# A change to a kernel

A Trainium2 kernel in raw Bass. Each change is traced through the code before it is run; then its result is given, and at the end why.

## The inputs

From the reference program:

~~~python
kernel_name = 'mk_macaron_d1_jaxref_r8_90f061'
~~~

The reference program's inputs, by name, type and shape:

~~~text
L0_attn_x: float32 [8, 1024, 128]
L0_attn_W_in: float32 [128, 772]
L0_attn_conv_w: float32 [512, 4]
L0_attn_conv_b: float32 [512]
L0_attn_dt_bias: float32 [4]
L0_attn_A_log: float32 [4]
L0_attn_D: float32 [4]
L0_attn_norm_w: float32 [256]
L0_attn_W_out: float32 [256, 128]
L0_ffn_router_w: float32 [8, 128]
L0_ffn_w_gate: float32 [8, 128, 256]
L0_ffn_w_up: float32 [8, 128, 256]
L0_ffn_w_down: float32 [8, 256, 128]
~~~

## The kernel

This version passes the check below. Parts that the changes do not touch are left out, as marked.

~~~python
import concourse.bass as bass
from concourse import mybir
from contextlib import ExitStack
P = 128
D = 128
BATCH, SEQ = 8, 1024
N = BATCH * SEQ
TILES = N // P
E = 8
H = 256
WROW = 4 * H + 2 * D
DOWN = 4 * H
LN_EPS = 1e-5
INNER = 2 * D
HEADS, HD = 4, 64
STATE = 128
# ... lines 17 to 20 left out
CT = SEQ // P
FLOOR = -110.0
# ... lines 23 to 31 left out
AX = mybir.AxisListType
# ... lines 33 to 53 left out
class Chain:
    def __init__(self, eng, sem, base=0):
        self.eng, self.sem, self.base, self.n = eng, sem, base, 0
    def __call__(self, ins):
        ins.then_inc(self.sem, 1)
        self.n += 1
        self.eng.wait_ge(self.sem, self.base + self.n)
def bc(ap, shape):
    return ap.broadcast_to(shape)
def need(eng, sem, count):
    if count > 0:
        eng.wait_ge(sem, count)
def build(nc, io, out):
    ctx = ExitStack()
    with ctx:
        def sb(name, shape, dt=fp32):
            return ctx.enter_context(nc.sbuf_tensor(name, shape, dt))
        def sem(name):
            return ctx.enter_context(nc.semaphore(name))
# ... lines 73 to 78 left out
        x_sb = sb("x_sb", [P, TILES, D])
        xn_sb = sb("xn_sb", [P, TILES, D])
        ident = sb("ident", [P, P])
# ... lines 82 to 88 stand in the diff
        thresh = sb("thresh", [P, MOST])
        tile_no = sb("tile_no", [P, 2 * (MOST + SPARE)])
        zeros = sb("zeros", [P, 4 * D])
        rw_sb = sb("rw_sb", [D, E])
        wc = [sb("wc_high", [D, CONV_K, CONV], f32r), sb("wc_low", [D, CONV_K, CONV], f32r)]
        wz = [sb("wz_high", [D, ZW], f32r), sb("wz_low", [D, ZW], f32r)]
        conv_b = sb("conv_b", [P, CH])
        w_out = sb("w_out", [P, 2, D])
# ... lines 97 to 102 stand in the diff
        w_dram = nc.dram_tensor("w_split", (E * P, WROW), fp32, kind="Internal").ap()
        xd_dram = [nc.dram_tensor(f"x_dispatched{h}", ((2 * (n + SPARE) - 1) * P, D), fp32, kind="Internal").ap()
                   for h, n in enumerate(X_HOMES)]
# ... lines 106 to 110 left out
        def guess(c, r, v):
            c(nc.vector.tensor_scalar(r.bitcast(i32), v.bitcast(i32), -0.5, float(0x5F3759DF), ALU.mult, ALU.add))
        def refine(c, r, v, tmp, times):
            for _ in range(times):
                c(nc.vector.tensor_tensor(tmp, r, r, ALU.mult))
                c(nc.vector.scalar_tensor_tensor(out=tmp, in0=tmp, scalar=-0.5, in1=v, op0=ALU.mult, op1=ALU.mult))
                c(nc.vector.scalar_tensor_tensor(out=r, in0=tmp, scalar=1.5, in1=r, op0=ALU.add, op1=ALU.mult))
        class Norms:
# ... lines 119 to 123 left out
            def __init__(self):
                self.st = sb("ln_stats", [P, CT, 6])
                self.mv = sb("ln_moments", [P, CT, 2])
                self.var = sb("ln_var", [P, CT])
                self.tmp = sb("ln_newton", [P, CT])
                self.rstd = sb("ln_rstd", [P, CT])
                self.shift = sb("ln_shift", [P, CT])
                self.more = sb("ln_rstd_and_one", [P, CT])
# ... lines 132 to 159 left out
            def plus(self, act, b, h, more=None, shift=None):
                more = self.more[:] if more is None else more
# ... lines 162 to 168 left out
        class Turned:
# ... lines 170 to 183 left out
            def high(self, act, b, h, ps):
                act.wait_ge(self.s_tr, 2 * b + h + 1)
                nc.scalar.activation(self.xT[0][:, 4 + 512 * h:516 + 512 * h], ps, ACT.Copy).then_inc(self.s_xh, 1)
            def low(self, dve, b, h, ps):
                dve.wait_ge(self.s_xh, 2 * b + h + 1)
                cols = slice(4 + 512 * h, 516 + 512 * h)
                nc.vector.tensor_tensor(self.xT[1][:, cols], ps, self.xT[0][:, cols].bitcast(fp32),
                                        ALU.subtract).then_inc(self.s_xl, 1)
        turned = Turned()
        class MixerWeights:
            STEPS = CONV_K + 2
            def __init__(self, tb):
                self.w_in = tb("w_in", [D, ZW + CONV])
                self.cw = tb("conv_w_rows", [D, CONV_K, CONV])
                self.scaled = tb("w_scaled", [D, CONV])
# ... lines 199 to 210 left out
            def load_a(self, act):
                act.dma_start(neg_a[:], io["A_log"].partition_broadcast(P)).then_inc(self.s_a_in, 16)
            def start(self, dve):
                self.c = Chain(dve, self.s_chain)
                dve.wait_ge(self.s_in, 16 * 7)
            def split(self, high, low, of):
                self.c(nc.vector.tensor_copy(high, of))
                self.c(nc.vector.tensor_tensor(low, of, high.bitcast(fp32), ALU.subtract))
            def dve(self, dve, step):
                c = self.c
                if step < CONV_K:
                    c(nc.vector.tensor_tensor(self.scaled[:], self.w_in[:, INNER:INNER + CONV], self.cw[:, step, :], ALU.mult))
                    self.split(wc[0][:, step, :], wc[1][:, step, :], self.scaled[:])
                elif step == CONV_K:
                    for to, of in ((slice(0, INNER), slice(0, INNER)), (slice(INNER, ZW), slice(INNER + CONV, ZW + CONV))):
                        self.split(wz[0][:, to], wz[1][:, to], self.w_in[:, of])
# ... lines 227 to 232 stand in the diff
            def exp_a(self, act):
                act.wait_ge(self.s_al, 1)
                nc.scalar.activation(neg_a[:], neg_a[:], ACT.Exp).then_inc(self.s_a, 1)
            def negate_a(self, dve, c):
                dve.wait_ge(self.s_a, 1)
                c(nc.vector.tensor_scalar(neg_a[:], neg_a[:], -1.0, None, ALU.mult))
        class Setup:
# ... lines 240 to 259 left out
            def fill(self, eng, part):
                home, first, end = self.FILLS[part]
                eng.wait_ge(self.s_zero, 1)
                at = first * P
                for n, r in (((end - first) // 4 * 4, 4), ((end - first) % 4, (end - first) % 4)):
                    if n:
                        to = xd_dram[home][at:at + n * P, :].rearrange("(j p r) d -> p j (r d)", p=P, r=r)
                        eng.dma_start(to, bc(zeros[:, 0:r * D].unsqueeze(1), list(to.shape))).then_inc(self.s_fill[part], 16)
                        at += n * P
            def wait_filled(self, eng, part):
                _, first, end = self.FILLS[part]
                eng.wait_ge(self.s_fill[part], 16 * (((end - first) // 4 > 0) + ((end - first) % 4 > 0)))
            def high(self, act, e):
                act.wait_ge(self.s_raw[e // 2], 96)
                w = w_res[:, e, :]
                nc.scalar.activation(w[:, 0:2 * H], w[:, 2 * H:4 * H].bitcast(fp32), ACT.Copy).then_inc(self.s_high, 1)
            def low(self, dve, e):
                dve.wait_ge(self.s_high, e + 1)
                w = w_res[:, e, :]
                nc.vector.tensor_tensor(w[:, 2 * H:4 * H], w[:, 2 * H:4 * H].bitcast(fp32), w[:, 0:2 * H].bitcast(fp32),
                                        ALU.subtract).then_inc(self.s_split, 1)
# ... lines 281 to 283 left out
            def pool(self, pool):
                c = Chain(pool, sem("constants_chain"))
                nc.gpsimd.memset(zeros[:], 0.0).then_inc(self.s_zero, 1)
                nc.gpsimd.memset(ones[:], 1.0)
                nc.gpsimd.memset(ones_bf[:], 1.0)
                nc.gpsimd.memset(ident[:], 0.0)
                c(nc.gpsimd.memset(earlier8[:], 1.0))
                up = dict(pattern=[[1, P]], base=0, channel_multiplier=-1, fill=0.0)
                down = dict(pattern=[[-1, P]], base=0, channel_multiplier=1)
# ... lines 293 to 299 stand in the diff
                                          (tile_no, [[1, 2 * (MOST + SPARE)]], 0)):
                    last = nc.gpsimd.iota(to[:], pattern=pattern, base=base, channel_multiplier=0,
                                          allow_small_or_imprecise_dtypes=True)
                c(last)
                pool.sem_inc(self.s_const, 1)
        gate = sb("gate", [P, 2, TILES])
        gsum = sb("gate_sum", [P, TILES])
        row = [sb("row1", [P, TILES], i32), sb("row2", [P, TILES], i32)]
        expert_of = sb("expert_of", [P, 2 * max(PAIRS1, PAIRS2)], i32)
        cleared = sb("cleared", [P, 1])
# ... lines 310 to 318 left out
        class Combine:
# ... lines 320 to 322 left out
            def __init__(self, tb, layer, groups):
                self.shift = TILES * layer
# ... lines 325 to 340 left out
            def dve(self, dve, t):
# ... lines 342 to 344 left out
                nc.vector.scalar_tensor_tensor(out=x_sb[:, t, :], in0=y[0][:], scalar=gate[:, 0, t:t + 1],
                                               in1=x_sb[:, t, :], op0=ALU.mult, op1=ALU.add).then_inc(self.s_one, 1)
                dve.wait_ge(self.s_one, n + 1)
                nc.vector.scalar_tensor_tensor(out=x_sb[:, t, :], in0=y[1][:], scalar=gate[:, 1, t:t + 1],
                                               in1=x_sb[:, t, :], op0=ALU.mult, op1=ALU.add).then_inc(self.s_both, 1)
        class Router:
# ... lines 351 to 417 left out
            def norm(self, act, k, part, first):
                act.wait_ge(self.s_ms, part + 1)
# ... lines 420 to 432 left out
            def xT_copy(self, act, k, ps):
                need(act, self.s_lg, k - 3)
                act.wait_ge(self.s_tr, k + 1)
                nc.scalar.activation(self.xT[k % 4][:], ps, ACT.Copy).then_inc(self.s_xT, 1)
# ... lines 437 to 531 left out
            def exponential(self, act, groups):
                tiles = slice(groups[0].first, groups[-1].end)
                act.wait_ge(self.s_selb, groups[-1].index + 1)
                nc.scalar.activation(gate[:, :, tiles], self.best[:, :, tiles], ACT.Exp, scale=-1.0).then_inc(self.s_gt, 1)
# ... lines 536 to 568 left out
        class Experts:
            def __init__(self, tag, tb, groups, router, two_banks, first_rows=None):
# ... lines 571 to 587 left out
                self.s_sg = sem(f"{tag}_silu")
# ... lines 589 to 638 left out
            def gate_up(self, pe, i):
# ... lines 640 to 642 left out
                for u in range(self.live(i)):
                    w = self.weights(i, u)
                    to = b_gu[i % 2][:, u * 512:(u + 1) * 512]
                    high, low = self.xh[i % 3][:, u * P:(u + 1) * P], self.xl[i % 3][:, u * P:(u + 1) * P]
# ... lines 647 to 658 left out
            def down(self, pe, i):
# ... lines 660 to 669 left out
            def silu(self, act, i):
# ... lines 671 to 673 left out
                nc.scalar.activation(self.sg[i % 2][:, 0:n, :], b_gu[i % 2][:].rearrange("p (u f) -> p u f", u=2)[:, 0:n, 0:H],
                                     ACT.Silu).then_inc(self.s_sg, 1)
# ... lines 676 to 681 left out
            def x_high(self, act, i):
# ... lines 683 to 685 left out
                nc.scalar.activation(self.xh[i % 3][:, 0:n], b_x[:, 0:n], ACT.Copy).then_inc(self.s_xh, 1)
            def hidden(self, dve, i):
                dve.wait_ge(self.s_sg, i + 1)
# ... lines 689 to 744 left out
        class LastRows:
# ... lines 746 to 751 left out
            def factors(self, dve, ch, r):
                rows, route = slice(CT, 2 * CT), slice(0, CT)
                dve.wait_ge(self.s_q2, CT * BATCH)
                ch(nc.vector.tensor_scalar(r.var[:, rows], self.ssq[:], 1.0 / INNER, LN_EPS, ALU.mult, ALU.add))
                ch(nc.vector.tensor_scalar(r.newton[:, rows], self.ssq2[:], 1.0 / D, None, ALU.mult))
                for j in range(CT):
                    nc.vector.bn_aggr(r.mv[:, j, :], r.st[:, j, :])
                ch(nc.vector.scalar_tensor_tensor(out=r.var[:, rows], in0=r.var[:, rows], scalar=LN_EPS, in1=r.newton[:, rows],
                                                  op0=ALU.mult, op1=ALU.add))
                ch(nc.vector.tensor_scalar(r.var[:, route], r.mv[:, route, 1], LN_EPS, None, ALU.add))
                rsqrt(ch, r.rstd[:, 0:2 * CT], r.var[:, 0:2 * CT], r.newton[:, 0:2 * CT])
                r.shifts(dve, route)
            def finish(self, dve, r):
                dve.wait_ge(norms.s_plus, 2 * BATCH)
                for c in range(CT):
                    t = TILES - CT + c
                    last = nc.vector.scalar_tensor_tensor(out=x_sb[:, t, :], in0=self.ob[:, c, :], scalar=r.rstd[:, CT + c:CT + c + 1],
                                                          in1=x_sb[:, t, :], op0=ALU.mult, op1=ALU.add)
                last.then_inc(self.s_x2, 1)
                dve.wait_ge(self.s_x2, BATCH)
        def mixer(tmp, r, s_w2, setup, first_rows, kept, stored, gates1):
            def tb(name, shape, dt=fp32):
                return tmp.enter_context(nc.sbuf_tensor(name, shape, dt))
            fetched_later = [g for g in LAYER1 if g.first >= SOON]
            combine = Combine(tb, 0, LAYER1)
            xTb = turned.xT
            side = [shared[:, s * SIDE:(s + 1) * SIDE].bitcast(fp32) for s in range(2)]
# ... lines 779 to 793 stand in the diff
            xsd = [tb(f"x_skip{i}", [P, HEADS, HD]) for i in range(2)]
            state = tb("state", [STATE, HEADS, HD])
            y = [tb(f"y{i}", [P, HEADS, HD]) for i in range(2)]
            junk = tb("squares", [P, INNER])
            junk2 = tb("squares2", [P, D])
            yT = tb("yT", [P, INNER])
# ... lines 800 to 808 left out
            stmp = tb("state_decayed", [STATE, HEADS, HD])
            b_acc, b_z, b_seg, b_g, b_tok, b_y, b_up = banks[0:2], banks[2], banks[3], banks[4], banks[5], banks[6], banks[7]
# ... lines 811 to 815 left out
            s_si = sem("m_silu")
            s_sz = sem("m_silu_z")
# ... lines 818 to 829 stand in the diff
            s_x1 = sem("m_x_dt")
            s_xw = sem("m_x_end")
# ... lines 832 to 841 left out
            B = BATCH
# ... lines 843 to 852 left out
            FREE = TILES - 2 * CT + 5
            def turned_y(t):
                return b_up[:, INNER:] if t < FREE else b_acc[t % 2][:, 0:INNER]
# ... lines 856 to 864 left out
            with nc.Block(no_gpsimd_drain=True) as block:
                @block.gpsimd
                def _(pool):
                    def skip(t):
                        pool.wait_ge(s_tc, t + 1)
                        if t >= 2:
# ... lines 871 to 884 stand in the diff
                            r.scatter(pool, GROUP_OF[n // CT], n)
                @block.sync
                def _(sp):
                    setup.fill(sp, 4)
                    setup.fill(sp, 5)
                    def weights(e):
                        sp.dma_start(w_res[:, e, :].bitcast(fp32), w_dram[e * P:(e + 1) * P, :]).then_inc(s_w2, 16)
                    sp.wait_ge(s_mid, TILES - CT)
                    sp.wait_ge(s_y, TILES - CT)
# ... lines 894 to 896 left out
                    for e, read in ((4, s_tk), (5, s_tk), (6, s_g), (7, s_mid)):
                        sp.wait_ge(read, TILES)
                        weights(e)
                @block.tensor
                def _(pe):
# ... lines 902 to 934 left out
                            pe.wait_ge(s_q2, used[1])
                    g_read = [None]
# ... lines 937 to 942 stand in the diff
                        cs = cT[b % 2]
# ... lines 944 to 964 stand in the diff
                                g_bank_free(pe)
                                r.counts(pe, g, b_g[:, 0:g.tiles * E], b_g[:, 384:384 + E])
                                g_read[0] = (r.s_cread, g.index + 1)
                    def mid(t):
                        b, c = divmod(t, CT)
# ... lines 970 to 975 left out
                        if c:
                            pe.matmul(b_y[:, INNER:], cT[b % 2][3][:, c * P:(c + 1) * P],
                                      state[:].rearrange("p h d -> p (h d)"), start=True, stop=True)
                        pe.wait_ge(s_mm, t + 1)
                        for h in range(HEADS):
                            pe.matmul(b_y[:, h * HD:(h + 1) * HD], mm[i][:, h, :], xdt[i][:, h, :], start=True, stop=True)
                        pe.wait_ge(s_xw, t + 1)
                        pe.matmul(b_up[:, 0:INNER], tok[i][:, INNER:INNER + STATE], xw[i][:].rearrange("p h d -> p (h d)"),
                                  start=True, stop=True).then_inc(s_mid, 1)
                    def turn_y(t):
# ... lines 986 to 988 left out
                        else:
                            pe.wait_ge(s_ce, 8 * B)
                            pe.wait_ge(s_yc, t - 1)
                        for k in range(2):
                            last = pe.transpose(turned_y(t)[:, k * P:(k + 1) * P],
                                                y[t % 2][:].rearrange("p h d -> p (h d)")[:, k * P:(k + 1) * P], ident[:])
# ... lines 995 to 1004 left out
                    for g in range(8):
                        conv(0, g)
# ... lines 1007 to 1013 stand in the diff
                        b, c = divmod(t, CT)
                        more = b + 1 < B
                        if t + 1 < TILES:
                            front(t + 1)
                        if c == 5 and b + 2 < B:
                            turn(b + 2)
                        convs = [(b + ahead, g) for ahead, g in CONVS[c] if b + ahead < B and (ahead, g) != EARLY]
# ... lines 1021 to 1027 left out
                        if more and c < ZSTEPS:
# ... lines 1029 to 1036 left out
                        if more and c < ZSTEPS:
# ... lines 1038 to 1046 left out
                        for q in range(ROUTED):
                            h = since(t, q, TURN)
                            if h in (0, 1):
# ... lines 1050 to 1052 left out
                                g_read[0] = (r.s_xT, KS * q + 2 * h + 2)
                    turn_y(TILES - 1)
                    project(TILES - 1)
                @block.scalar
                def _(act):
                    def x_high(b):
                        for h in range(2):
                            act.wait_ge(s_z, CT * b)
                            act.wait_ge(s_cv, 8 * b)
                            turned.high(act, b, h, b_acc[h][:])
# ... lines 1063 to 1070 left out
                    def z_copy(b, c):
                        act.wait_ge(s_z, CT * b + c + 1)
                        nc.scalar.activation(zr[b % 2][:, c, :], b_z[:, 0:ZW], ACT.Copy).then_inc(s_zc, 1)
                    def silus(b):
# ... lines 1075 to 1078 left out
                            last = nc.scalar.activation(cT[b % 2][k][:], cT[b % 2][k][:], ACT.Silu)
                        last.then_inc(s_si, 1)
                        nc.scalar.activation(zr[b % 2][:, :, 0:INNER], zr[b % 2][:, :, 0:INNER], ACT.Silu).then_inc(s_sz, 1)
# ... lines 1082 to 1095 stand in the diff
                        act.wait_ge(s_tk, t + 1)
                        if t >= 2:
                            act.wait_ge(s_mid, t - 1)
                            act.wait_ge(s_xd, t - 1)
                        n = INNER + STATE
                        nc.scalar.activation(tok[i][:, 0:n], b_tok[:, 0:n], ACT.Copy).then_inc(s_tc, 1)
                        if c == 0:
                            if b >= 2:
# ... lines 1104 to 1109 stand in the diff
                        act.wait_ge(s_yt, t + 1)
                        if t >= 1:
                            act.wait_ge(s_o, t)
                        nc.scalar.activation(yT[:], turned_y(t), ACT.Copy).then_inc(s_yc, 1)
# ... lines 1114 to 1119 left out
                    def out_copy(t):
                        b, c = divmod(t, CT)
                        act.wait_ge(s_o, t + 1)
                        nc.scalar.activation(ob[b % 2][:, c, :], b_z[:, 0:D], ACT.Copy)
# ... lines 1124 to 1133 left out
                        if g in (4, 5):
                            act.wait_ge(norms.s_factors, 2)
                            norms.act(act, 1, g - 4)
# ... lines 1137 to 1144 stand in the diff
                    for h in range(2):
                        norms.plus(act, 1, h)
                    conv_copy(1, 2)
                    for t in range(TILES):
                        b, c = divmod(t, CT)
# ... lines 1150 to 1161 stand in the diff
                            z_copy(b + 1, 2 * c)
                        for ahead, g in CONVS[c]:
                            if b + ahead < B:
                                conv_copy(b + ahead, g)
                        if more and c == 5:
# ... lines 1167 to 1169 left out
                        if more and c < ZSTEPS:
                            z_copy(b + 1, 2 * c + 1)
                        for q in range(ROUTED):
                            h = since(t, q, TURN)
                            if h in (0, 1):
                                act.wait_ge(r.s_tr, KS * q + 2 * h + 2)
                                for n in range(2):
                                    r.xT_copy(act, KS * q + 2 * h + n, b_g[:, n * 2 * P:(n + 1) * 2 * P])
                            half = since(t, q, NORM)
                            if half in (0, 1):
# ... lines 1180 to 1187 stand in the diff
                        if b + 2 < B and c in (6, 7):
                            norms.plus(act, b + 2, c - 6, rstd_one[:], shift2[:, 0:CT])
                    y_copy(TILES - 1)
                    out_copy(TILES - 1)
                @block.vector
                def _(dve):
                    ch = Chain(dve, norms.s_chain, norms.chained)
                    rc = Chain(dve, r.s_ch)
                    def residual(t):
# ... lines 1197 to 1199 left out
                        norms.stats(ch, t)
                    def x_low(b):
                        for h in range(2):
                            turned.low(dve, b, h, b_acc[h][:])
                    def dt_raw(b):
# ... lines 1205 to 1207 left out
                        ch(nc.vector.tensor_tensor(d[:], z[:, :, INNER:], bc(dt_bias[:].unsqueeze(1), [P, CT, HEADS]), ALU.add))
                        ch(nc.vector.tensor_scalar(e3[:], d[:], -1.0, None, ALU.mult))
                        nc.vector.tensor_tensor(e1[:], d[:], e3[:], ALU.max).then_inc(s_d0, 1)
                    def dt_end(b):
                        d = dt[b % 2]
                        dve.wait_ge(s_d1, b + 1)
                        ch(nc.vector.tensor_scalar(e3[:], e2[:], 2.0, None, ALU.add))
                        ch(nc.vector.reciprocal(e3[:], e3[:]))
                        ch(nc.vector.tensor_tensor(e2[:], e2[:], e3[:], ALU.mult))
                        ch(nc.vector.tensor_tensor(e1[:], e2[:], e2[:], ALU.mult))
                        ch(nc.vector.tensor_scalar(e3[:], e1[:], 2.0 / 15, None, ALU.mult))
                        for n in (13, 11, 9, 7, 5, 3):
# ... lines 1220 to 1235 stand in the diff
                        hd = [P, HEADS, HD]
# ... lines 1237 to 1244 stand in the diff
                    def after_mid(t):
                        b, c = divmod(t, CT)
                        i = t % 2
                        hd = [P, HEADS, HD]
                        up = b_up[:, 0:INNER].rearrange("p (h d) -> p h d", d=HD)
                        yd, yo = (b_y[:, n * INNER:(n + 1) * INNER].rearrange("p (h d) -> p h d", d=HD) for n in range(2))
                        if c:
                            ch(nc.vector.tensor_tensor(stmp[:], state[:], bc(exs[b % 2][:, 1, c, :].unsqueeze(2), hd), ALU.mult))
                        dve.wait_ge(s_mid, t + 1)
                        if c:
                            nc.vector.tensor_tensor(state[:], stmp[:], up, ALU.add).then_inc(s_st, 1)
# ... lines 1256 to 1261 left out
                        if c:
                            ch(nc.vector.tensor_tensor(y[i][:], yo, bc(exs[b % 2][:, 0, c, :].unsqueeze(2), hd), ALU.mult))
                            ch(nc.vector.tensor_tensor(y[i][:], y[i][:], xsd[i][:], ALU.add))
                            nc.vector.tensor_tensor(y[i][:], y[i][:], yd, ALU.add).then_inc(s_yd, 1)
                        else:
                            nc.vector.tensor_tensor(y[i][:], xsd[i][:], yd, ALU.add).then_inc(s_yd, 1)
                        dve.wait_ge(s_yd, t + 1)
                        dve.wait_ge(s_sz, b + 1)
                        nc.vector.tensor_tensor(y[i][:], y[i][:], zr[b % 2][:, c, 0:INNER].rearrange("p (h d) -> p h d", d=HD),
# ... lines 1271 to 1290 left out
                    def factors(b):
                        low, high = (0 if b else CT), (2 * CT if b < 2 else 3 * CT)
# ... lines 1293 to 1299 left out
                        if b < B:
                            nc.vector.scalar_tensor_tensor(out=shift2[:, 0:high - CT], in0=mv2[:, 0:high - CT, 0], scalar=-1.0,
                                                           in1=rstd3[:, CT:high], op0=ALU.mult, op1=ALU.mult).then_inc(s_fac, 1)
# ... lines 1303 to 1320 left out
                    for t in range(TILES):
# ... lines 1322 to 1326 left out
                        if b + 2 < B and c == 5:
# ... lines 1328 to 1332 left out
                        for q in range(ROUTED):
# ... lines 1334 to 1338 left out
                            if since(t, q, COUNTS) == 0:
                                r.needs(dve, rc, g, b_g[:, 384:384 + E])
                                r.bases(dve, rc, g, b_g[:, 0:g.tiles * E])
# ... lines 1342 to 1347 left out
                        if t + AHEAD < TILES:
# ... lines 1349 to 1351 left out
                        for q in range(ROUTED):
                            if q in LAST_OF and since(t, q, CHOOSE) == 0:
                                r.choose(dve, rc, LAST_OF[q], 1)
# ... lines 1355 to 1361 stand in the diff
                                if since(t, q, STATS[n]) == 0:
                                    at = CT * q + 4 * n
                                    r.stats(dve, rc, range(at, at + 4), CT * q)
                    r.chained = rc.n
                    norms.chained += ch.n
# ... lines 1367 to 1378 left out
        class Placing:
            def __init__(self, r, g, part_first, taken, chosen, stages):
                self.r, self.g, self.part_first, self.taken, self.chosen = r, g, part_first, taken, chosen
                self.stages = stages
                self.bases_read = chosen + stages[BASES]
                self.rows_known = chosen + stages[ROWS2]
                self.known = chosen + stages[TABLE]
            def pe(self, pe, i):
                if i == self.chosen + self.stages[COUNT]:
# ... lines 1388 to 1440 left out
        def first_stage(tmp, mixer_weights, setup):
            def tb(name, shape, dt=fp32):
                return tmp.enter_context(nc.sbuf_tensor(f"f1_{name}", shape, dt))
# ... lines 1444 to 1469 left out
            with nc.Block(no_gpsimd_drain=True) as block:
                @block.sync
                def _(sp):
                    setup.load_x(sp, 0)
                    sp.dma_start(rw_sb[:], io["router_wT"]).then_inc(setup.s_rw, 16)
# ... lines 1475 to 1491 left out
                    sp.wait_ge(setup.s_wst, 16 * E)
                @block.gpsimd
                def _(pool):
                    setup.pool(pool)
                    for g in LAYER1:
                        setup.wait_filled(pool, g.index)
# ... lines 1498 to 1508 left out
                def _(pe):
                    pe.wait_ge(setup.s_const, 1)
                    pe.wait_ge(setup.s_rw, 16)
# ... lines 1512 to 1526 left out
                    for i in range(-3, PAIRS1 + 2):
                        if i == 0:
                            pe.wait_ge(setup.s_split, E)
# ... lines 1530 to 1573 left out
                def _(dve):
                    c = Chain(dve, r.s_ch)
                    ln_chain = Chain(dve, norms.s_chain)
                    def stats(g, at=0):
                        for b in range(g.first // CT, (g.end + CT - 1) // CT):
                            dve.wait_ge(setup.s_x[b], 16)
# ... lines 1580 to 1598 left out
                    dve.wait_ge(setup.s_const, 1)
# ... lines 1600 to 1611 left out
                    for i in range(-3, PAIRS1 + 2):
# ... lines 1613 to 1615 left out
                        if i in STATS:
                            at = late.first + 4 * (i - STATS[0])
                            dve.wait_ge(setup.s_x[at // CT], 16)
# ... lines 1619 to 1652 left out
        def last_stage(tmp, r, s_w2, setup, first_rows, last_rows):
# ... lines 1654 to 1678 left out
            with nc.Block(no_gpsimd_drain=True) as block:
                @block.sync
                def _(sp):
# ... lines 1682 to 1696 left out
                    sp.wait_ge(s_out, 16 * TILES // 2)
                @block.gpsimd
                def _(pool):
                    for part in (4, 5):
                        setup.wait_filled(pool, part)
# ... lines 1702 to 1750 left out
        setup = Setup()
# ... lines 1752 to 1785 left out
~~~

## The check

Each version is built for the chip and then run in the instruction-level simulator with its race detector on. The run must end, and the outputs must be finite and agree with the reference within bounds. A version can fail by a data race, a semaphore race, a deadlock, NaN or inf, wrong values, a read of memory that it has not written, or a refusal by the build. The simulator fills memory that was never written with NaN and refuses most reads of bytes that still belong to an earlier tile. The race detector takes semaphore waits and drains, with what follows from them, as order. Queue order serves between TensorE's matmuls and transposes, except in the row-tile case below; on another engine it does not order a compute instruction's write after an earlier compute instruction's read, whatever the distance. It also counts as data races, when nothing orders them, two engines on one PSUM bank and 32-partition quadrant, reads included; two matmuls from different row tiles of one tiling mode into one bank and quadrant; and two Pool instructions in which different Q7 cores both read or both write the same 16 partitions, the cores being counted from each operand's start partition. A wait on an engine's compute instruction covers its earlier compute instructions. Most reads of SBUF or PSUM bytes last written under another tensor's name are refused, padding included.

## Change 1, to the kernel above

~~~diff
--- before.py
+++ after.py
@@ -82,7 +82,7 @@
         before_bf = sb("before_bf", [P, P], bf16)
         ones_bf = sb("ones_bf", [P, P], bf16)
         upto = sb("upto", [P, P])
-        after = sb("after", [P, P])
+        not_after = sb("not_after", [P, P], bf16)
         ones = sb("ones", [P, P])
         rank8 = sb("rank8", [P, E])
         earlier8 = sb("earlier8", [P, E, E])
@@ -97,6 +97,9 @@
         dt_bias = sb("dt_bias", [P, HEADS])
         neg_a = sb("neg_a", [P, HEADS])
         d_skip = sb("d_skip", [P, HEADS])
+        part = sb("part", [P, 4])
+        head_of = sb("head_of", [P, HEADS])
+        chunk_of = sb("chunk_of", [P, CT])
         SIDE = CH * SEQ + CT * ZW
         shared = sb("shared", [P, 2 * SIDE], f32r)
         w_res = shared[:, 0:E * WROW].rearrange("p (e f) -> p e f", e=E)
@@ -227,6 +230,23 @@
                 else:
                     for k in range(2):
                         c(nc.vector.tensor_scalar(w_out[:, k, :], w_out[:, k, :], self.norm_w[:, k:k + 1], None, ALU.mult))
+                    self.parts()
+            def parts(self):
+                c = self.c
+                c(nc.vector.tensor_scalar(not_after[:], ident[:], -32768.0, None, ALU.mult))
+                low, same = self.scaled[:, 0:32], self.scaled[:, 32:64]
+                c(nc.vector.tensor_tensor(low, ident[:, 32:64], ident[:, 96:128], ALU.add))
+                c(nc.vector.tensor_tensor(same, ident[:, 0:32], ident[:, 64:96], ALU.add))
+                c(nc.vector.tensor_reduce(part[:, 0:1], same, AX.X, ALU.add))
+                c(nc.vector.tensor_reduce(part[:, 1:2], low, AX.X, ALU.add))
+                c(nc.vector.tensor_tensor(same, same, low, ALU.add))
+                c(nc.vector.tensor_reduce(part[:, 3:4], ident[:, 0:P // 2], AX.X, ALU.add))
+                c(nc.vector.tensor_reduce(part[:, 2:3], ident[:, P // 2:], AX.X, ALU.add))
+                c(nc.vector.tensor_tensor(part[:, 0:1], part[:, 0:1], part[:, 1:2], ALU.subtract))
+                c(nc.vector.tensor_reduce(head_of[:], same.rearrange("p (c h) -> p h c", h=HEADS), AX.X, ALU.add))
+                c(nc.vector.tensor_reduce(chunk_of[:], same.rearrange("p (c h) -> p c h", h=HEADS), AX.X, ALU.add))
+                c(nc.vector.tensor_tensor(same[:, 0:1], part[:, 3:4], part[:, 2:3], ALU.subtract))
+                c(nc.vector.tensor_scalar(chunk_of[:], chunk_of[:], same[:, 0:1], None, ALU.mult))
             def clamp_a(self, dve):
                 dve.wait_ge(self.s_a_in, 16)
                 nc.vector.tensor_scalar(neg_a[:], neg_a[:], 88.0, None, ALU.min).then_inc(self.s_al, 1)
@@ -293,7 +313,6 @@
                 nc.gpsimd.affine_select(out=ident[:], in_=ident[:], compare_op=ALU.not_equal, fill=1.0, **down)
                 nc.gpsimd.affine_select(out=before_bf[:], in_=ones_bf[:], compare_op=ALU.is_gt, **up)
                 nc.gpsimd.affine_select(out=upto[:], in_=ones[:], compare_op=ALU.is_ge, **up)
-                nc.gpsimd.affine_select(out=after[:], in_=ones[:], compare_op=ALU.is_gt, fill=0.0, **down)
                 nc.gpsimd.affine_select(out=earlier8[:], in_=earlier8[:], compare_op=ALU.is_gt,
                                         pattern=[[1, E], [-1, E]], base=0, channel_multiplier=0, fill=0.0)
                 for to, pattern, base in ((rank8, [[-1, E]], E), (thresh, [[P, MOST]], 0),
@@ -779,15 +798,16 @@
             cT = [[side[s][:, k * SEQ:(k + 1) * SEQ] for k in range(CH)] for s in range(2)]
             zr = [side[s][:, CH * SEQ:].rearrange("p (c w) -> p c w", w=ZW) for s in range(2)]
             dt = [tb(f"dt{s}", [P, CT, HEADS]) for s in range(2)]
-            da = [tb(f"da{s}", [P, CT, HEADS]) for s in range(2)]
+            da = tb("da", [P, 4, CT, HEADS])
+            sums_high, sums, sums_left, sums_right = (zeros[:, n * P:(n + 1) * P] for n in range(4))
+            chosen = tb("sums_chosen", [P, CT, P], f32r)
+            by_head = tb("sums_by_head", [P, HEADS, P], f32r)
             e1 = tb("softplus_e", [P, CT, HEADS])
             e2 = tb("softplus_s", [P, CT, HEADS])
             e3 = tb("softplus_q", [P, CT, HEADS])
             tok = [tb(f"tok{i}", [P, INNER + STATE]) for i in range(2)]
             exs = [tb(f"chunk_decay{i}", [P, 2, CT, HEADS]) for i in range(2)]
-            dam = [tb(f"da_masked{i}", [P, HEADS, P]) for i in range(2)]
             seg = [tb(f"decay{i}", [P, HEADS, P]) for i in range(2)]
-            gm = tb("g_masked", [P, P])
             mm = [tb(f"mix{i}", [P, HEADS, P]) for i in range(2)]
             xdt = [tb(f"x_dt{i}", [P, HEADS, HD]) for i in range(2)]
             xw = [tb(f"x_end{i}", [P, HEADS, HD]) for i in range(2)]
@@ -818,12 +838,14 @@
             s_d0 = sem("m_dt_raw")
             s_d1 = sem("m_dt_exp")
             s_da = sem("m_da")
-            s_dm = sem("m_da_masked")
+            s_cum = sem("m_sums")
+            s_hc = sem("m_sums_copied")
+            s_rl = sem("m_sums_laid_out")
+            s_lay = sem("m_sums_chain")
             s_xd = sem("m_x_skip")
             s_tk = sem("m_tokens_turned")
             s_tc = sem("m_tokens_copied")
             s_g = sem("m_g")
-            s_gm = sem("m_g_masked")
             s_sg = sem("m_segments")
             s_eg = sem("m_decays")
             s_mm = sem("m_mix")
@@ -871,14 +893,29 @@
                             pool.wait_ge(s_y, t - 1)
                         nc.gpsimd.tensor_tensor(xsd[t % 2][:], tok[t % 2][:, 0:INNER].rearrange("p (h d) -> p h d", d=HD),
                                                 bc(d_skip[:].unsqueeze(2), [P, HEADS, HD]), ALU.mult).then_inc(s_xd, 1)
+                    laid = Chain(pool, s_lay)
+                    def lay_out(b):
+                        pool.wait_ge(s_hc, b + 1)
+                        laid(nc.gpsimd.tensor_scalar(sums_high, sums_high, part[:, 0:1], None, ALU.mult))
+                        laid(nc.gpsimd.tensor_tensor(sums, sums, sums_high, ALU.add))
+                        nc.gpsimd.tensor_scalar(sums_left, sums, part[:, 2:3], part[:, 3:4], ALU.mult, ALU.add)
+                        laid(nc.gpsimd.tensor_scalar(sums_right, sums, part[:, 3:4], part[:, 2:3], ALU.mult, ALU.add))
+                        pool.wait_ge(s_sg, CT * b)
+                        nc.gpsimd.tensor_tensor(chosen[:], bc(sums_left.unsqueeze(1), [P, CT, P]),
+                                                bc(chunk_of[:].unsqueeze(2), [P, CT, P]), ALU.mult)
+                        nc.gpsimd.tensor_tensor(by_head[:], bc(sums_right.unsqueeze(1), [P, HEADS, P]),
+                                                bc(head_of[:].unsqueeze(2), [P, HEADS, P]), ALU.mult).then_inc(s_rl, 1)
                     stored.wait_stored(pool, PAIRS1)
                     for t in range(SOON, AHEAD + 2):
                         pool.wait_ge(s_ce, t - SOON + 1)
                         combine.pool(pool, t)
+                    lay_out(0)
                     skip(0)
                     for t in range(TILES):
                         if t + 1 < TILES:
                             skip(t + 1)
+                        if t % CT == 6 and t // CT + 1 < B:
+                            lay_out(t // CT + 1)
                         if t + AHEAD + 2 < TILES:
                             combine.pool(pool, t + AHEAD + 2)
                         for n in sends(t):
@@ -937,6 +974,10 @@
                     def g_bank_free(pe):
                         if g_read[0]:
                             pe.wait_ge(*g_read[0])
+                    def running_sums(b):
+                        pe.wait_ge(s_da, b + 1)
+                        pe.matmul(b_tok[:, INNER + STATE:], da[:].rearrange("p k c h -> p (k c h)"), upto[:], start=True, stop=True
+                                  ).then_inc(s_cum, 1)
                     def front(t):
                         b, c = divmod(t, CT)
                         cols = slice(c * P, (c + 1) * P)
@@ -944,21 +985,23 @@
                         pe.wait_ge(s_si, b + 1)
                         if t >= 1:
                             pe.wait_ge(s_eg, t)
-                        pe.wait_ge(s_da, b + 1)
+                        if c == CT - 1 and b + 1 < B:
+                            running_sums(b + 1)
                         for j, k in enumerate((0, 1, 2)):
                             last = pe.transpose(b_tok[:, j * P:(j + 1) * P], cs[k][:, cols], ident[:])
                         if c == 0:
-                            every = da[b % 2][:].rearrange("p c h -> p (c h)")
+                            every = da[:, 0].rearrange("p c h -> p (c h)")
                             at, n = INNER + STATE, CT * HEADS
                             pe.matmul(b_tok[:, at:at + n], upto[:], every, start=True, stop=True)
                             last = pe.matmul(b_tok[:, at + n:at + 2 * n], ones[:], every, start=True, stop=True)
                         last.then_inc(s_tk, 1)
                         g_bank_free(pe)
                         pe.matmul(b_g[:, 0:P], cs[2][:, cols], cs[3][:, cols], start=True, stop=True).then_inc(s_g, 1)
-                        g_read[0] = (s_gm, t + 1)
-                        pe.wait_ge(s_dm, t + 1)
-                        pe.matmul(b_seg[:], after[:], dam[t % 2][:].rearrange("p h i -> p (h i)"), start=True,
-                                  stop=True).then_inc(s_sg, 1)
+                        g_read[0] = (s_mm, t + 1)
+                        pe.wait_ge(s_rl, b + 1)
+                        pe.matmul(b_seg[:], chosen[:, c, :], by_head[:].rearrange("p h i -> p (h i)"), start=True, stop=False)
+                        pe.matmul(b_seg[:].rearrange("p (h i) -> p h i", h=HEADS), before_bf[:],
+                                  bc(not_after[:].unsqueeze(1), [P, HEADS, P]), start=False, stop=True).then_inc(s_sg, 1)
                     def count(t):
                         for q, g in LAST_OF.items():
                             if q < ROUTED and since(t, q, COUNTS) == 0:
@@ -1007,7 +1050,9 @@
                         zdt(0, g)
                     turn(1)
                     conv(1, 0)
+                    running_sums(0)
                     conv(1, 1)
+                    pe.wait_ge(s_hc, 1)
                     front(0)
                     conv(1, 2)
                     for t in range(TILES):
@@ -1082,14 +1127,11 @@
                     def dt_exp(b):
                         act.wait_ge(s_d0, b + 1)
                         nc.scalar.activation(e2[:], e1[:], ACT.Exp, scale=-1.0).then_inc(s_d1, 1)
-                    def mask(t):
-                        b, c = divmod(t, CT)
-                        act.wait_ge(s_da, b + 1)
-                        if t >= 2:
-                            act.wait_ge(s_sg, t - 1)
-                        for h in range(HEADS):
-                            last = nc.scalar.activation(dam[t % 2][:, h, :], upto[:], ACT.Copy, scale=da[b % 2][:, c, h:h + 1])
-                        last.then_inc(s_dm, 1)
+                    def copy_sums(b):
+                        act.wait_ge(s_cum, b + 1)
+                        need(act, s_rl, b)
+                        nc.scalar.activation(sums_high.bitcast(f32r), b_tok[:, INNER + STATE:], ACT.Copy)
+                        nc.scalar.activation(sums, b_tok[:, INNER + STATE:], ACT.Copy, scale=part[:, 1:2]).then_inc(s_hc, 1)
                     def front(t):
                         i = t % 2
                         b, c = divmod(t, CT)
@@ -1104,6 +1146,8 @@
                                 act.wait_ge(s_y, CT * (b - 1))
                             nc.scalar.activation(exs[b % 2][:].rearrange("p k c h -> p (k c h)"),
                                                  b_tok[:, n:n + 2 * CT * HEADS], ACT.Exp)
+                        if c == CT - 1 and b + 1 < B:
+                            copy_sums(b + 1)
                         act.wait_ge(s_sg, t + 1)
                         nc.scalar.activation(seg[i][:].rearrange("p h i -> p (h i)"), b_seg[:], ACT.Exp).then_inc(s_eg, 1)
                     def y_copy(t):
@@ -1137,8 +1181,9 @@
                     x_high(1)
                     dt_exp(0)
                     silus(0)
-                    mask(0)
-                    mask(1)
+                    for fill in (4, 5):
+                        setup.wait_filled(act, fill)
+                    copy_sums(0)
                     conv_copy(1, 0)
                     conv_copy(1, 1)
                     front(0)
@@ -1150,12 +1195,12 @@
                         more = b + 1 < B
                         if t + 1 < TILES:
                             front(t + 1)
+                        if more and c == 4:
+                            dt_exp(b + 1)
                         if c == 5:
                             y_copy(t - 1)
                             if b + 2 < B:
                                 x_high(b + 2)
-                        if t + 2 < TILES:
-                            mask(t + 2)
                         if t >= 1 and c != 5:
                             y_copy(t - 1)
                         if more and c < ZSTEPS:
@@ -1180,8 +1225,6 @@
                                 act.wait_ge(s_fac, q + 3)
                                 for n in (2 * half, 2 * half + 1):
                                     r.normed(act, KS * q + n, CT * q, rstd3[:, 2 * CT:], shift2[:, CT:])
-                        if more and c == 4:
-                            dt_exp(b + 1)
                         if b + 2 < B and c in (3, 4):
                             act.wait_ge(s_fac, b + 1)
                             norms.act(act, b + 2, c - 3, rstd3[:, CT:2 * CT], shift2[:, 0:CT])
@@ -1220,16 +1263,14 @@
                             ch(nc.vector.scalar_tensor_tensor(out=e3[:], in0=e3[:], scalar=2.0 / n, in1=e1[:], op0=ALU.add, op1=ALU.mult))
                         ch(nc.vector.scalar_tensor_tensor(out=e3[:], in0=e3[:], scalar=2.0, in1=e2[:], op0=ALU.add, op1=ALU.mult))
                         ch(nc.vector.scalar_tensor_tensor(out=d[:], in0=d[:], scalar=0.0, in1=e3[:], op0=ALU.max, op1=ALU.add))
-                        ch(nc.vector.tensor_tensor(da[b % 2][:], d[:], bc(neg_a[:].unsqueeze(1), [P, CT, HEADS]), ALU.mult))
-                        nc.vector.tensor_scalar(da[b % 2][:], da[b % 2][:], FLOOR, None, ALU.max).then_inc(s_da, 1)
+                        ch(nc.vector.tensor_tensor(e3[:], d[:], bc(neg_a[:].unsqueeze(1), [P, CT, HEADS]), ALU.mult))
+                        nc.vector.tensor_scalar(da[:].rearrange("p k c h -> p k (c h)"),
+                                                bc(e3[:].rearrange("p c h -> p (c h)").unsqueeze(1), [P, 4, CT * HEADS]), FLOOR, None,
+                                                ALU.max).then_inc(s_da, 1)
                         dve.wait_ge(s_da, b + 1)
                     def mix(t):
                         b, c = divmod(t, CT)
                         i = t % 2
-                        dve.wait_ge(s_g, t + 1)
-                        if t >= 1:
-                            dve.wait_ge(s_mm, t)
-                        nc.vector.tensor_tensor(gm[:], b_g[:, 0:P], upto[:], ALU.mult).then_inc(s_gm, 1)
                         dve.wait_ge(s_tc, t + 1)
                         if t >= 2:
                             dve.wait_ge(s_mid, t - 1)
@@ -1237,8 +1278,8 @@
                         nc.vector.tensor_tensor(xdt[i][:], tok[i][:, 0:INNER].rearrange("p (h d) -> p h d", d=HD),
                                                 bc(dt[b % 2][:, c, :].unsqueeze(2), hd), ALU.mult).then_inc(s_x1, 1)
                         dve.wait_ge(s_eg, t + 1)
-                        dve.wait_ge(s_gm, t + 1)
-                        nc.vector.tensor_tensor(mm[i][:], seg[i][:], bc(gm[:].unsqueeze(1), [P, HEADS, P]), ALU.mult
+                        dve.wait_ge(s_g, t + 1)
+                        nc.vector.tensor_tensor(mm[i][:], seg[i][:], bc(b_g[:, 0:P].unsqueeze(1), [P, HEADS, P]), ALU.mult
                                                 ).then_inc(s_mm, 1)
                         dve.wait_ge(s_x1, t + 1)
                         nc.vector.tensor_tensor(xw[i][:], xdt[i][:], bc(seg[i][:, :, P - 1:P], hd), ALU.mult).then_inc(s_xw, 1)
@@ -1355,7 +1396,7 @@
                                 r.select(dve, rc, LAST_OF[q])
                             if since(t, q, LOGITS) == 0:
                                 r.take(dve, CT * q, CT, GROUP_OF[q].first, b_g[:, 0:CT * E], q)
-                        if b + 1 < B and c == 5:
+                        if b + 1 < B and c == 4:
                             dt_end(b + 1)
                         for q in range(ROUTED):
                             for n in range(2):
~~~

### Trace

1. The diff in order.
 - Setup tensors: `after` is dropped. `not_after` (bf16), `part`, `head_of` and `chunk_of` are added.
 - `MixerWeights.parts` fills these on VectorE, with `self.scaled` as scratch.
 - The `affine_select` for `after` is removed.
 - Mixer tensors: `da` becomes one `[P,4,CT,HEADS]`. `zeros` is cut into four `[P,128]` sums. `chosen` and `by_head` (f32r) are added; `dam` and `gm` are dropped.
 - Semaphores: `s_cum`, `s_hc`, `s_rl`, `s_lay` in; `s_dm`, `s_gm` out.
 - Pool: `lay_out`. PE: `running_sums` into `b_tok[:,384:512]`, a new `b_seg` pair, and the `g_read` target. ACT: `copy_sums`, `dt_exp` moved earlier. DVE: `da` written four times over, `mix` reads `b_g` directly, `dt_end` at c == 4.

2. Are the selectors right? `low` is a one at p%32 for quadrants 1 and 3, `same` for quadrants 0 and 2. `part0` ends as +1 on quadrants 0,2 and -1 on 1,3; `part1` is 1 on 1,3; `part3` is 1 for p<64 and `part2` for p>=64. After adding, `same` is a one at p%32, so `head_of[p,h]` tests p%4 and `chunk_of[p,c]` tests (p%32)//4. The last scaling gives `chunk_of` +1 below 64 and -1 above. Each instruction is chained, so the scratch overwrite `same[:, 0:1]` follows its readers. All operands start at partition 0, so no quadrant mismatch arises. `ident` is ready because `dve.wait_ge(setup.s_const, 1)` precedes the loop at `range(-3, PAIRS1 + 2)`; the call site of the steps is left out.

3. Is the arithmetic the same? `running_sums` gives row m = 32k+4c+h, column i, the sum of da over p<=i. ACT writes the f32r rounding to `sums_high` and s*part1 to `sums`. Pool then forms `sums`: high on quadrants 0,2 and s-high on 1,3. `sums_left` is 1 for p<64 and sums above; `sums_right` is the reverse. The product over K is cum[i] (high plus low) minus cum[j] (high plus low), for chunk c and head h. The old matmul summed j<p<=i: equal for i>=j.

4. For i<j the old mask was `upto` in `gm`. The new second matmul uses `before_bf[p,j]` = 1 for j>p and `not_after` = -32768 on the diagonal, giving -32768 where j>i. The largest positive difference is under 128*110 = 14080, so exp sees below -18000 and yields 0. The `xw` column i=127 is never masked. The split into high and low keeps the rounding near fp32. Values stand.

5. PSUM accumulation in `b_seg`: start=True over the whole 2 KiB bank, then start=False over the same columns. The Trainium skill's PSUM page says the first clears the bits and sets them, and the second adds where set. Nothing else uses that bank between; `pe.wait_ge(s_eg, t)` guards it against the ACT read of the previous tile.

6. `b_tok` for t=7: PE waits `s_eg` >= 7, so ACT has finished front(6). `running_sums(1)` writes 384:512, then the transposes write 0:384. ACT front(7) copies tokens, then the sums, then `seg` increments `s_eg` to 8. PE front(8) waits `s_eg` >= 8 before overwriting 384:448, which covers the earlier ACT copies. For batch 0, `pe.wait_ge(s_hc, 1)` does this. No bank conflict.

7. Is single `da` overwritten too soon? Readers are `running_sums(b)` and the c == 0 pair in front(8b). `dt_end(b+1)` runs in DVE iteration 8b+4, after `mix` waited on `s_eg` for tiles past 8b, hence on `s_sg` behind those matmuls. `running_sums` itself waits `s_da`, so dropping the wait in front is covered on PE. `e3` is read last by the `da` write, and `dve.wait_ge(s_da, b + 1)` follows.

8. Is `zeros` still being read by the fill DMAs? Parts 4 and 5 are issued in this block; ACT waits both before `copy_sums(0)`, and Pool reaches `sums_left` only through `s_hc`. The earlier parts are waited by Pool over LAYER1 in the first stage. Any other later use of `zeros` would be in left-out lines; the printed fills are all before.

9. Reuse of sums for b=1: ACT waits `s_rl` >= 1, so `lay_out(0)` has ended, which orders ACT's writes and then Pool's rewriting of `sums_left` and `sums_right` after the earlier reads. Inside `lay_out` the chain orders every read after write; the wait on `sums_right` also covers `sums_left`. `chosen` and `by_head` are rewritten after `s_sg` >= 8b, i.e. after all eight reads of the previous batch. All Pool operands start at partition 0, so each core keeps its own 16 partitions, and Pool touches SBUF only.

10. Deadlock around batch change: PE front(8) in iteration 7 waits `s_rl` >= 2. `lay_out(1)` is in Pool iteration 6 after `skip(7)`; it needs `s_hc` 2 (ACT front(7), iteration 6) and `s_sg` 8 (PE front(7), iteration 6). None needs front(8). `copy_sums(1)` needs `s_cum` 2, which needs `dt_end(1)` in DVE iteration 4. At b = 7 no new sums are made. Prologue: `lay_out(0)` sits behind `combine.pool` up to AHEAD+1, which waits `s_ce`; the values of SOON and AHEAD are left out. ACT passes `copy_sums(0)` without needing `s_rl`, so conv copies 0 and 1 of batch 1 still proceed.

11. `dt_exp(b+1)` now precedes `y_copy(t-1)` at c == 4. It needs `dt_raw(b+1)`, whose call is left out; z copies end at c == 3 only if ZSTEPS is 4. If `dt_raw` stood behind `after_mid(t)` and `mid(t)` behind that `y_copy`, a cycle would form. The printed lines do not show such an order, so this remains the open risk.

12. `mix` without `gm`: `mm` reads `b_g`, one PSUM tensor on VectorE, legal. PE's next write to that bank waits `(s_mm, t + 1)`. Does this make a new cycle? `mm` needs `s_eg` t+1 from `seg`, whose matmul PE issues in the same front, before any later bank wait. None. `mm[i]` reuse is guarded by `s_mid` >= t-1; `seg[i]` by ACT's wait on the same, as mid waits `s_mm` and `s_xw`.

13. Space: chosen 4096 + by_head 2048 + da 256 replace dam 4096 + gm 512, so about +1.8 KiB in the mixer, less some 0.2 KiB outside. The total cannot be formed.

14. Forecast: no fault in the printed lines. The riskiest new access is the reuse of `zeros`, closed by `setup.wait_filled(act, fill)` and `need(act, s_rl, b)`. What remains is a possible deadlock through unseen order at c == 4 or in the prologue, and space. A pass is expected.

Verdict before the run: it passes the check (chance of passing: 73 in 100).

### Result

The version passed the check. It also gave the right result on a Trainium2 chip.

## Why change 1 passed

A near version failed with a data race:

~~~text
RaceCondition: Serialization hazard (Pool instruction with Q7 core 4 reading SBUF partitions 64-79 then Pool instruction with Q7 core 0 reading SBUF partitions 64-79): the earlier instruction completes at semaphore $111 >= 192 and engine Pool has only waited for $111 >= 160 when the current instruction issues; two Q7 cores both reading, or both writing, the same 16 SBUF partitions at the same time can corrupt data and hang the Pool engine (seen on trn2 hardware). Make the Pool engine wait for the earlier instruction's completion before it issues the current one.
Earlier instruction:
[cut]
~~~

From that version to this one (the hunks that bear on the fault; 3 others are left out):

~~~diff
--- before.py
+++ after.py
@@ -98,5 +98,5 @@
         neg_a = sb("neg_a", [P, HEADS])
         d_skip = sb("d_skip", [P, HEADS])
-        part = sb("part", [P, 2])
+        part = sb("part", [P, 4])
         head_of = sb("head_of", [P, HEADS])
         chunk_of = sb("chunk_of", [P, CT])
@@ -240,8 +240,12 @@
                 c(nc.vector.tensor_reduce(part[:, 0:1], same, AX.X, ALU.add))
                 c(nc.vector.tensor_reduce(part[:, 1:2], low, AX.X, ALU.add))
+                c(nc.vector.tensor_tensor(same, same, low, ALU.add))
+                c(nc.vector.tensor_reduce(part[:, 3:4], ident[:, 0:P // 2], AX.X, ALU.add))
+                c(nc.vector.tensor_reduce(part[:, 2:3], ident[:, P // 2:], AX.X, ALU.add))
                 c(nc.vector.tensor_tensor(part[:, 0:1], part[:, 0:1], part[:, 1:2], ALU.subtract))
-                c(nc.vector.tensor_tensor(same, same, low, ALU.add))
                 c(nc.vector.tensor_reduce(head_of[:], same.rearrange("p (c h) -> p h c", h=HEADS), AX.X, ALU.add))
                 c(nc.vector.tensor_reduce(chunk_of[:], same.rearrange("p (c h) -> p c h", h=HEADS), AX.X, ALU.add))
+                c(nc.vector.tensor_tensor(same[:, 0:1], part[:, 3:4], part[:, 2:3], ALU.subtract))
+                c(nc.vector.tensor_scalar(chunk_of[:], chunk_of[:], same[:, 0:1], None, ALU.mult))
             def clamp_a(self, dve):
                 dve.wait_ge(self.s_a_in, 16)
@@ -796,5 +800,5 @@
             dt = [tb(f"dt{s}", [P, CT, HEADS]) for s in range(2)]
             da = tb("da", [P, 4, CT, HEADS])
-            sums_high, sums = zeros[:, 0:P].bitcast(f32r), zeros[:, P:2 * P]
+            sums_high, sums, sums_left, sums_right = (zeros[:, n * P:(n + 1) * P] for n in range(4))
             chosen = tb("sums_chosen", [P, CT, P], f32r)
             by_head = tb("sums_by_head", [P, HEADS, P], f32r)
@@ -891,25 +895,19 @@
                                                 bc(d_skip[:].unsqueeze(2), [P, HEADS, HD]), ALU.mult).then_inc(s_xd, 1)
                     laid = Chain(pool, s_lay)
-                    def constants():
-                        top, low = slice(0, P // 2), slice(P // 2, P)
-                        nc.gpsimd.tensor_copy(chosen[top], bc(chunk_of[top].unsqueeze(2), [P // 2, CT, P]))
-                        laid(nc.gpsimd.tensor_copy(by_head[low], bc(head_of[low].unsqueeze(2), [P // 2, HEADS, P])))
-                        laid(nc.gpsimd.tensor_scalar(chunk_of[low], chunk_of[low], -1.0, None, ALU.mult))
                     def lay_out(b):
-                        top, low = slice(0, P // 2), slice(P // 2, P)
                         pool.wait_ge(s_hc, b + 1)
-                        high = zeros[:, 0:P]
-                        laid(nc.gpsimd.tensor_scalar(high, high, part[:, 0:1], None, ALU.mult))
-                        laid(nc.gpsimd.tensor_tensor(sums[:], sums[:], high, ALU.add))
+                        laid(nc.gpsimd.tensor_scalar(sums_high, sums_high, part[:, 0:1], None, ALU.mult))
+                        laid(nc.gpsimd.tensor_tensor(sums, sums, sums_high, ALU.add))
+                        nc.gpsimd.tensor_scalar(sums_left, sums, part[:, 2:3], part[:, 3:4], ALU.mult, ALU.add)
+                        laid(nc.gpsimd.tensor_scalar(sums_right, sums, part[:, 3:4], part[:, 2:3], ALU.mult, ALU.add))
                         pool.wait_ge(s_sg, CT * b)
-                        nc.gpsimd.tensor_tensor(chosen[low], bc(sums[low].unsqueeze(1), [P // 2, CT, P]),
-                                                bc(chunk_of[low].unsqueeze(2), [P // 2, CT, P]), ALU.mult)
-                        nc.gpsimd.tensor_tensor(by_head[top], bc(sums[top].unsqueeze(1), [P // 2, HEADS, P]),
-                                                bc(head_of[top].unsqueeze(2), [P // 2, HEADS, P]), ALU.mult).then_inc(s_rl, 1)
+                        nc.gpsimd.tensor_tensor(chosen[:], bc(sums_left.unsqueeze(1), [P, CT, P]),
+                                                bc(chunk_of[:].unsqueeze(2), [P, CT, P]), ALU.mult)
+                        nc.gpsimd.tensor_tensor(by_head[:], bc(sums_right.unsqueeze(1), [P, HEADS, P]),
+                                                bc(head_of[:].unsqueeze(2), [P, HEADS, P]), ALU.mult).then_inc(s_rl, 1)
                     stored.wait_stored(pool, PAIRS1)
                     for t in range(SOON, AHEAD + 2):
                         pool.wait_ge(s_ce, t - SOON + 1)
                         combine.pool(pool, t)
-                    constants()
                     lay_out(0)
                     skip(0)
~~~

It could most easily have broken in the Pool work around `lay_out`, which in the near version handled the two halves of the partitions in separate instructions. Every operand now starts at partition 0: `chosen[:]`, `by_head[:]`, `sums_left`, `sums_right`, `chunk_of[:]`. Cores are counted from an operand's start partition, so core 4 has partitions 64-79 each time.

The near version sliced `low = slice(P // 2, P)`. An operand such as `head_of[low]` starts at 64, so core 0 reads 64-79. The message shows an earlier Pool instruction with core 4 on the same partitions: it completes at 192, and Pool had waited only for 160. The instructions themselves are cut. The earlier one is likely an indirect DMA of `combine.pool`, since values 32 apart fit DMA increments of 16, and the later one likely the first `low` copy in `constants()`.

This version does not add that wait. `sums_left` is 1 for p<64 and the sums above, `sums_right` the reverse, and the sign is folded into `chunk_of` by VectorE, so no half-width Pool instruction is left in the printed lines.

The deciding rule comes from the message and the check; the GPSIMD page of the Trainium skill supports it in saying that consecutive Pool instructions are not a barrier between cores.

The trace in hindsight. Step 9 decided it: "All Pool operands start at partition 0, so each core keeps its own 16 partitions". That closes exactly the hazard the near version met.

The sums in steps 4, 6 and 13 recount: -32768 + 14080 = -18688, columns 384:448 and 384:512, and 1792 bytes of mixer growth.

Left-out lines carried steps 2 (the call of the weight steps), 5 (other users of `b_seg`), 7 (the `mix` calls), 8 (which parts `LAYER1` covers), 10 (`SOON`, `AHEAD`), 11 (`dt_raw`, `ZSTEPS`) and 13. The pass settles the open doubts of steps 10, 11 and 13: no deadlock at c == 4 or in the prologue, and the space suffices.

To carry over. When a change adds Pool compute on part of the partitions, compare the start partition of each operand with those of earlier Pool instructions not yet waited for; full-width operands with per-partition factors keep each core on its own 16 partitions.
